# A change to a kernel

A Trainium2 kernel in Tile. Each change is traced through the code before it is run; then its result is given, and at the end why.

## The reference

~~~python
import numpy as np
import jax
import jax.numpy as jnp
def _softmax(x, axis=-1):
    return jax.nn.softmax(x, axis=axis)
def _gelu(x):
    return jax.nn.gelu(x, approximate=True)
def _silu(x):
    return jax.nn.silu(x)
def _sigmoid(x):
    return jax.nn.sigmoid(x)
def _layernorm(x, axis=-1, eps=1e-05):
    m = jnp.mean(x, axis=axis, keepdims=True)
    v = jnp.var(x, axis=axis, keepdims=True)
    return (x - m) / jnp.sqrt(v + eps)
def _scatter_add(tgt, idx, src, axis=0):
    return tgt.at[idx].add(src)
def _segment_sum(src, seg, n):
    return jax.ops.segment_sum(src, seg, n)
kernel_name = 'mk_recurrent_d1_jaxref_r2_63b9a3'
def setup_inputs(seed: int=0):
    np.random.seed(seed)
    _w = jnp.asarray
    def _L0_attn_setup():
        import jax, jax.numpy as jnp
        import numpy as np
        import math
        B, L, D, N = (8, 2048, 512, 16)
        key = jax.random.key(seed)
        k1, k2, k3, k4, k5, k6 = jax.random.split(key, 6)
        return {'x': jax.random.normal(k1, (B, L, D), dtype=jnp.float32), 'delta': jax.random.normal(k2, (D, N, 1), dtype=jnp.float32), 'alpha': jax.random.normal(k3, (D, N, 1), dtype=jnp.float32), 'beta': jax.random.normal(k4, (D, N, 1), dtype=jnp.float32), 'gamma': jax.random.normal(k5, (D, N), dtype=jnp.float32), 'omega': jax.random.normal(k6, (D,), dtype=jnp.float32)}
    _L0_attn_in = _L0_attn_setup()
    def _L0_ffn_setup():
        import jax, jax.numpy as jnp
        import numpy as np
        D_MODEL = 512
        NUM_EXPERTS = 8
        TOP_K = 2
        key = jax.random.key(seed)
        ks = jax.random.split(key, 5)
        scale = 1.0 / np.sqrt(D_MODEL)
        x = jax.random.normal(ks[0], (4, 1024, D_MODEL), dtype=jnp.float32)
        We = jax.random.uniform(ks[1], (NUM_EXPERTS, D_MODEL, D_MODEL), jnp.float32, -scale, scale)
        be = jax.random.uniform(ks[2], (NUM_EXPERTS, D_MODEL), jnp.float32, -scale, scale)
        Wg = jax.random.uniform(ks[3], (NUM_EXPERTS, D_MODEL), jnp.float32, -scale, scale)
        bg = jax.random.uniform(ks[4], (NUM_EXPERTS,), jnp.float32, -scale, scale)
        return {'x': x, 'We': We, 'be': be, 'Wg': Wg, 'bg': bg}
    _L0_ffn_in = _L0_ffn_setup()
    _d = {'L0_attn_x': _L0_attn_in['x'], 'L0_attn_delta': _L0_attn_in['delta'], 'L0_attn_alpha': _L0_attn_in['alpha'], 'L0_attn_beta': _L0_attn_in['beta'], 'L0_attn_gamma': _L0_attn_in['gamma'], 'L0_attn_omega': _L0_attn_in['omega'], 'L0_ffn_We': _L0_ffn_in['We'], 'L0_ffn_be': _L0_ffn_in['be'], 'L0_ffn_Wg': _L0_ffn_in['Wg'], 'L0_ffn_bg': _L0_ffn_in['bg']}
    _x0 = _d['L0_attn_x']
    _d['L0_attn_x'] = jax.random.normal(jax.random.fold_in(jax.random.key(seed), 1), (2, 4096, 512), dtype=_x0.dtype)
    del _x0
    return _d
def reference(L0_attn_x, L0_attn_delta, L0_attn_alpha, L0_attn_beta, L0_attn_gamma, L0_attn_omega, L0_ffn_We, L0_ffn_be, L0_ffn_Wg, L0_ffn_bg):
    def _L0_attn_ref(x, delta, alpha, beta, gamma, omega):
        import jax, jax.numpy as jnp
        import numpy as np
        import math
        B, L, D, N = (8, 2048, 512, 16)
        b, l, d = x.shape
        n_state = gamma.shape[-1]
        scale = math.sqrt(1.0 / n_state)
        residual = x * omega
        xt = jnp.swapaxes(x, -1, -2)
        p = jax.nn.sigmoid(delta)
        a = jax.nn.sigmoid(alpha)
        q = 1.0 - p * a
        t = jnp.arange(l, dtype=x.dtype)
        vander = t[None, None, :] * jnp.log(q)
        kernel = p * beta * jnp.exp(vander)
        k = jnp.einsum('dnl,dn->dl', kernel, gamma * scale)
        n_fft = 2 * l
        k_f = jnp.fft.rfft(k, n=n_fft)
        x_f = jnp.fft.rfft(xt, n=n_fft)
        out = jnp.fft.irfft(x_f * k_f, n=n_fft)[..., :l]
        return jnp.swapaxes(out, -1, -2) + residual
    def _L0_ffn_ref(x, We, be, Wg, bg):
        import jax, jax.numpy as jnp
        import numpy as np
        D_MODEL = 512
        NUM_EXPERTS = 8
        TOP_K = 2
        B, S, D = x.shape
        xf = x.reshape(-1, D)
        gate_logits = xf @ Wg.T + bg
        topk_vals, topk_idx = jax.lax.top_k(gate_logits, TOP_K)
        gate_w = jax.nn.softmax(topk_vals, axis=-1)
        all_out = jnp.einsum('nd,ehd->neh', xf, We) + be
        sel = jnp.take_along_axis(all_out, topk_idx[:, :, None], axis=1)
        out = jnp.sum(sel * gate_w[:, :, None], axis=1)
        return out.reshape(B, S, D)
    x = L0_attn_x
    xn = _layernorm(x, axis=-1)
    s = _L0_attn_ref(xn, L0_attn_delta, L0_attn_alpha, L0_attn_beta, L0_attn_gamma, L0_attn_omega)
    g = _silu(_L0_ffn_ref(xn, L0_ffn_We, L0_ffn_be, L0_ffn_Wg, L0_ffn_bg))
    x = x + s * g
    return x
_drawn_inputs = setup_inputs
def setup_inputs(seed=0):
    import zlib
    import numpy as np
    out = dict(_drawn_inputs(seed))
    spreads = {}
    factors = {'L0_ffn_be': 4.592}
    for name, (base, spread) in spreads.items():
        noise = np.random.default_rng([zlib.crc32(name.encode()), seed]).standard_normal(out[name].shape)
        drawn = base * np.exp(spread * noise) if base else spread * noise
        out[name] = jnp.asarray(drawn.astype(out[name].dtype))
    for name, factor in factors.items():
        out[name] = (out[name] * factor).astype(out[name].dtype)
    return out
~~~

## The kernel

This version passes the check below. Lines that stand in the diff are not repeated here, as marked.

~~~python
from contextlib import ExitStack
import concourse.bass as bass
import concourse.tile as tile
from concourse import mybir
# ... lines 5 to 15 stand in the diff
    tc: tile.TileContext,
    x: bass.AP,
    x_rev: bass.AP,
    params: bass.AP,
    omega: bass.AP,
    w_e: bass.AP,
    b_e: bass.AP,
    w_g: bass.AP,
    b_g: bass.AP,
    out: bass.AP,
# ... lines 26 to 78 stand in the diff
            nc.vector.tensor_mul(q, pa[:, 0, :], pa[:, 1, :])
            nc.vector.tensor_scalar(q, q, -1.0, 1.0, ALU.mult, ALU.add)
            nc.scalar.activation(lnq, q, AF.Ln)
            nc.vector.tensor_mul(coef, pa[:, 0, :], par[:, 2, :])
            nc.vector.scalar_tensor_tensor(
                coef, par[:, 3, :], float(N) ** -0.5, coef, ALU.mult, ALU.mult
            )
            kp = su.tile([P, KD, 2 * P], FP)
            nc.gpsimd.memset(kp, 0.0)
            for dt in range(KD):
                k = kp[:, dt, P - 1 : 2 * P - 1]
                for n in range(N):
                    i = G + dt * N + n
                    e = su2.tile([P, P], FP)
                    nc.scalar.activation(e, steps[:, 0:P], AF.Exp, scale=lnq[:, i : i + 1])
                    nc.vector.scalar_tensor_tensor(
                        k, e, coef[:, i : i + 1], k, ALU.mult, ALU.add
                    )
                nc.vector.tensor_add(k[:, 0:1], k[:, 0:1], om[:, dt : dt + 1])
            nc.sync.dma_start(out=k_dram.rearrange("(dt p) m -> p dt m", p=P), in_=kp)
            own = su.tile([P, GD], FP)
            nc.gpsimd.memset(own, 1.0)
            nc.gpsimd.affine_select(
                out=own, in_=own, compare_op=ALU.is_ge, fill=0.0,
                base=0, pattern=[[-N, GD]], channel_multiplier=1,
            )
            nc.gpsimd.affine_select(
                out=own, in_=own, compare_op=ALU.is_ge, fill=0.0,
                base=N - 1, pattern=[[N, GD]], channel_multiplier=-1,
            )
            nc.vector.tensor_mul(
                coef_m,
# ... lines 111 to 153 stand in the diff
            nc.gpsimd.memset(a[:, :, :, 0:1], 0.0)
# ... lines 155 to 161 stand in the diff
                in_=bass.AP(src.tensor, src.offset, [[1, P], [2 * P, GD], [1, P]]),
            )
            powers = small.tile([P, P + 1], FP)
            nc.scalar.activation(powers, steps, AF.Exp, scale=lnq[:, g : g + 1])
            pw = ps_w.tile([P, P], FP)
            nc.tensor.transpose(pw, powers[:, 0:P], ident)
            w = work.tile([P, P], FP)
            nc.vector.tensor_copy(w, pw)
# ... lines 170 to 176 stand in the diff
                add[:, :, :, 1:CB],
# ... lines 178 to 184 stand in the diff
            s = work.tile([P, GD * C], FP)
            nc.vector.tensor_tensor_scan(
# ... lines 187 to 302 stand in the diff
):
    import numpy as np
    import concourse.bacc as bacc
    from concourse.bass_utils import run_bass_kernel_spmd
    x = np.asarray(L0_attn_x)
    B, L, D = x.shape
    N = np.asarray(L0_attn_gamma).shape[-1]
    NE = np.asarray(L0_ffn_We).shape[0]
    C, KD = B * L // P, D // P
    def two_layouts(a):
        a = np.asarray(a).reshape(D, N)
# ... lines 314 to 330 stand in the diff
    arrays = {f"in_{k}": np.ascontiguousarray(a) for k, a in arrays.items()}
    nc = bacc.Bacc("TRN2", target_bir_lowering=False, num_devices=1)
    args = [
# ... lines 334 to 340 stand in the diff
    return r.results[0]["out_0"].reshape(B, L, D)
~~~

## The check

Each version is built for the chip and then run in the instruction-level simulator with its race detector on. The run must end, and the outputs must be finite and agree with the reference within bounds. A version can fail by a data race, a semaphore race, a deadlock, NaN or inf, wrong values, a read of memory that it has not written, or a refusal by the build. The simulator fills memory that was never written with NaN and refuses most reads of bytes that still belong to an earlier tile. Tile gives a tile its slot at its first write; tiles of one tag take their slots in the order in which the code first writes them, while other ready work may be reordered; a deadlock over slots is found when the kernel is built. The race detector takes semaphore waits and drains, with what follows from them, as order. Queue order serves between TensorE's matmuls and transposes, except in the row-tile case below; on another engine it does not order a compute instruction's write after an earlier compute instruction's read, whatever the distance. It also counts as data races, when nothing orders them, two engines on one PSUM bank and 32-partition quadrant, reads included; two matmuls from different row tiles of one tiling mode into one bank and quadrant; and two Pool instructions in which different Q7 cores both read or both write the same 16 partitions, the cores being counted from each operand's start partition. A wait on an engine's compute instruction covers its earlier compute instructions. Most reads of SBUF or PSUM bytes last written under another tensor's name are refused, padding included.

## Change 1, to the kernel above

~~~diff
--- before.py
+++ after.py
@@ -5,11 +5,16 @@
 from concourse.masks import make_identity
 from concourse._compat import with_exitstack
 FP = mybir.dt.float32
+BF = mybir.dt.bfloat16
 U32 = mybir.dt.uint32
+I32 = mybir.dt.int32
 AF = mybir.ActivationFunctionType
 ALU = mybir.AluOpType
+AX = mybir.AxisListType
 P = 128
 EPS = 1e-5
+SX = 4
+NOWHERE = float(1 << 20)
 @with_exitstack
 def tile_ssm_then_moe(
     ctx: ExitStack,
@@ -26,53 +31,65 @@
     n_batch: int,
 ):
     nc = tc.nc
-    C, _, D = x.shape
+    C, _, D = x_rev.shape
+    T = C * P
     NE = w_e.shape[0]
     KD = D // P
     N = params.shape[2] * P // (2 * D)
     GD = P // N
     G = D // GD
     CB = C // n_batch
-    HALF = NE // 2
+    NT = C + NE - 1
+    QD = D // 4
+    GQ = QD // GD
     PSUM = bass.MemoryType.PSUM
     const = ctx.enter_context(tc.tile_pool(name="const", bufs=1))
-    psum_stats = ctx.enter_context(tc.tile_pool(name="psum_stats", bufs=1, space=PSUM))
     dram = ctx.enter_context(tc.tile_pool(name="dram", bufs=1, space=bass.MemoryType.DRAM))
-    xs = const.tile([P, D, C], FP)
-    w_lo = const.tile([P, HALF, KD, D], FP)
+    k_dram = dram.tile([D, 2 * P], FP)
+    s_dram = dram.tile([T, D + SX], FP)
+    y_dram = dram.tile([NT * P, D], FP)
     ident = const.tile([P, P], FP)
-    be_sb = const.tile([NE, D], FP)
-    wg_sb = const.tile([P, KD, NE], FP)
-    gate_c = const.tile([P, 2, NE], FP)
-    mean_rstd = psum_stats.tile([P, 2, C], FP)
-    k_dram = dram.tile([D, 2 * P], FP)
+    x_idx = [const.tile([P, NT], U32, name=f"x_idx{r}") for r in range(2)]
+    y_idx = const.tile([P, NT], U32)
+    o_idx = const.tile([P, NT], U32)
+    e_idx = [const.tile([P, NT], I32, name=f"e_idx{r}") for r in range(2)]
     make_identity(nc, ident)
-    nc.gpsimd.iota(
-        gate_c[:, 1, :], pattern=[[1, NE]], base=0, channel_multiplier=0,
-        allow_small_or_imprecise_dtypes=True,
-    )
+    def bc(ap, *shape):
+        return ap.to_broadcast(list(shape))
     with ExitStack() as ab:
         abc = ab.enter_context(tc.tile_pool(name="ab_const", bufs=1))
-        ld = ab.enter_context(tc.tile_pool(name="ab_load", bufs=4))
-        small = ab.enter_context(tc.tile_pool(name="ab_small", bufs=3))
+        ps_l = ab.enter_context(tc.tile_pool(name="ps_l", bufs=1, space=PSUM))
+        quarters = ab.enter_context(tc.tile_pool(name="quarters", bufs=5))
+        xs = [quarters.tile([P, QD, C], FP, tag="q", name=f"xs{i}") for i in range(4)]
         steps = abc.tile([P, P + 1], FP)
         carry = abc.tile([P, GD * n_batch, CB], FP)
-        flip = abc.tile([P, P], FP)
         eps = abc.tile([P, 1], FP)
         lnq = abc.tile([P, 2 * G], FP)
         coef = abc.tile([P, 2 * G], FP)
         coef_m = abc.tile([P, G, GD], FP)
-        stats = abc.tile([P, 2, C], FP)
+        stats = abc.tile([P, C, 4], FP)
+        wg_sb = abc.tile([P, KD, NE], FP)
+        gate_b = abc.tile([P, NE], FP)
+        flip = abc.tile([P, P], FP)
+        lg = ps_l.tile([P, C, NE], FP)
         nc.gpsimd.iota(
             steps, pattern=[[1, P + 1]], base=0, channel_multiplier=0,
             allow_small_or_imprecise_dtypes=True,
         )
         nc.gpsimd.memset(eps, EPS)
-        with tc.tile_pool(name="setup", bufs=1) as su, tc.tile_pool(name="setup2", bufs=3) as su2:
+        with ExitStack() as ph0:
+            su = ph0.enter_context(tc.tile_pool(name="setup", bufs=1))
+            su2 = ph0.enter_context(tc.tile_pool(name="setup2", bufs=2))
+            ld = ph0.enter_context(tc.tile_pool(name="x_load", bufs=2))
+            small = ph0.enter_context(tc.tile_pool(name="small", bufs=2))
+            xtp = ph0.enter_context(tc.tile_pool(name="xnT", bufs=2))
+            ps_t = ph0.enter_context(tc.tile_pool(name="ps_t", bufs=3, space=PSUM))
             par = su.tile([P, 4, 2 * G], FP)
             om = su.tile([P, KD], FP)
             nc.sync.dma_start(out=par, in_=params)
             nc.sync.dma_start(out=om, in_=omega)
+            nc.sync.dma_start(out=wg_sb, in_=w_g)
+            nc.sync.dma_start(out=gate_b, in_=b_g.to_broadcast([P, NE]))
             pa = su.tile([P, 2, 2 * G], FP)
             q = su.tile([P, 2 * G], FP)
             nc.scalar.activation(pa, par[:, 0:2, :], AF.Sigmoid)
@@ -111,43 +128,196 @@
                 own.unsqueeze(1).to_broadcast([P, G, GD]),
                 coef[:, 0:G].unsqueeze(2).to_broadcast([P, G, GD]),
             )
-        nc.gpsimd.memset(carry, 1.0)
-        nc.gpsimd.memset(carry[:, :, 0:1], 0.0)
-        nc.gpsimd.memset(flip, 0.0)
+            nc.gpsimd.memset(carry, 1.0)
+            nc.gpsimd.memset(carry[:, :, 0:1], 0.0)
+            nc.gpsimd.memset(flip, 0.0)
+            nc.gpsimd.affine_select(
+                out=flip, in_=flip, compare_op=ALU.not_equal, fill=1.0,
+                base=1 - P, pattern=[[1, P]], channel_multiplier=1,
+            )
+            LC = 4
+            for c in range(0, C, LC):
+                xt = ld.tile([P, LC, D], FP, tag="ld")
+                nc.sync.dma_start(out=xt, in_=x_rev[c : c + LC].rearrange("c p d -> p c d"))
+                st = small.tile([P, LC, 6], FP)
+                mv = small.tile([P, LC, 2], FP)
+                for i in range(LC):
+                    nc.vector.bn_stats(st[:, i, :], xt[:, i, :])
+                    nc.vector.bn_aggr(mv[:, i, :], st[:, i, :])
+                rstd = stats[:, c : c + LC, 3]
+                nc.vector.tensor_copy(stats[:, c : c + LC, 2], mv[:, :, 0])
+                nc.scalar.activation(rstd, mv[:, :, 1], AF.Sqrt, bias=eps)
+                nc.vector.reciprocal(rstd, rstd)
+                for i in range(LC):
+                    nc.vector.tensor_scalar(
+                        xt[:, i, :], xt[:, i, :], stats[:, c + i, 2:3], stats[:, c + i, 3:4],
+                        ALU.subtract, ALU.mult,
+                    )
+                    for qi in range(4):
+                        nc.gpsimd.tensor_copy(
+                            xs[qi][:, :, c + i], xt[:, i, qi * QD : (qi + 1) * QD]
+                        )
+                    pt = ps_t.tile([P, KD, P], FP)
+                    for k in range(KD):
+                        nc.tensor.transpose(pt[:, k, :], xt[:, i, k * P : (k + 1) * P], ident)
+                    xnT = xtp.tile([P, KD, P], FP)
+                    nc.scalar.copy(xnT, pt)
+                    for k in range(KD):
+                        nc.tensor.matmul(
+                            lg[:, c + i, :], xnT[:, k, :], wg_sb[:, k, :],
+                            start=k == 0, stop=k == KD - 1,
+                        )
+        rt = ab.enter_context(tc.tile_pool(name="route", bufs=1))
+        rt2 = ab.enter_context(tc.tile_pool(name="route2", bufs=2))
+        def rtile(name, shape=None, dt=FP):
+            return rt.tile(shape or [P, C, NE], dt, name=name)
+        iota_e = rtile("iota_e", [P, NE])
+        iota_s = rtile("iota_s", [P, P], BF)
+        iota_f = rtile("iota_f", [P, P])
+        mask = rtile("mask", [P, NE, C])
+        tri = rtile("tri", [P, P])
+        ones = rtile("ones", [P, P])
+        back = rtile("back", [P, 1])
+        nc.gpsimd.iota(
+            iota_e, pattern=[[1, NE]], base=-NE, channel_multiplier=0,
+            allow_small_or_imprecise_dtypes=True,
+        )
+        nc.gpsimd.iota(
+            iota_f, pattern=[[1, P]], base=0, channel_multiplier=0,
+            allow_small_or_imprecise_dtypes=True,
+        )
+        nc.gpsimd.tensor_copy(iota_s, iota_f)
+        nc.gpsimd.iota(
+            back, pattern=[[1, 1]], base=P - 1, channel_multiplier=-1,
+            allow_small_or_imprecise_dtypes=True,
+        )
+        nc.gpsimd.memset(mask, 1.0)
+        nc.gpsimd.memset(mask[:, :, 0:1], 0.0)
+        nc.gpsimd.memset(ones, 1.0)
+        nc.gpsimd.memset(tri, 1.0)
         nc.gpsimd.affine_select(
-            out=flip, in_=flip, compare_op=ALU.not_equal, fill=1.0,
-            base=1 - P, pattern=[[1, P]], channel_multiplier=1,
+            out=tri, in_=tri, compare_op=ALU.is_gt, fill=0.0,
+            base=0, pattern=[[1, P]], channel_multiplier=-1,
         )
-        LC = 2
-        for c in range(0, C, LC):
-            xt = ld.tile([P, LC, D], FP, tag="ld")
-            nc.sync.dma_start(out=xt, in_=x_rev[c : c + LC].rearrange("c p d -> p c d"))
-            st = small.tile([P, LC, 6], FP)
-            mv = small.tile([P, LC, 2], FP)
-            for i in range(LC):
-                nc.vector.bn_stats(st[:, i, :], xt[:, i, :])
-                nc.vector.bn_aggr(mv[:, i, :], st[:, i, :])
-            rstd = stats[:, 1, c : c + LC]
-            nc.vector.tensor_copy(stats[:, 0, c : c + LC], mv[:, :, 0])
-            nc.scalar.activation(rstd, mv[:, :, 1], AF.Sqrt, bias=eps)
-            nc.vector.reciprocal(rstd, rstd)
-            for i in range(LC):
+        logits = rtile("logits")
+        ohs = [rtile("oh0"), rtile("oh1")]
+        tmp = rtile("tmp")
+        tmp2 = logits
+        tops = [rtile("top0", [P, C]), rtile("top1", [P, C])]
+        first = rtile("first", [P, C])
+        lo = [rtile(f"lo{r}", [P, C]) for r in range(2)]
+        hi = [rtile(f"hi{r}", [P, C]) for r in range(2)]
+        i32 = rtile("i32", [P, 2, C], I32)
+        te = rtile("te", [P, 5, NE])
+        te_i = rtile("te_i", [P, NE], I32)
+        ef = rtile("ef", [P, 2, NT])
+        ts = rtile("ts", [P, 4, NT])
+        def top2():
+            nc.vector.tensor_add(logits, lg, bc(gate_b.unsqueeze(1), P, C, NE))
+            for r in range(2):
+                top, oh = tops[r], ohs[r]
+                nc.vector.tensor_reduce(top, logits, AX.X, ALU.max)
+                nc.vector.tensor_tensor(
+                    oh, logits, bc(top.unsqueeze(2), P, C, NE), ALU.is_equal
+                )
+                nc.vector.scalar_tensor_tensor(
+                    tmp, oh, -float(NE), bc(iota_e.unsqueeze(1), P, C, NE), ALU.mult, ALU.add
+                )
+                nc.vector.tensor_reduce(first, tmp, AX.X, ALU.min)
+                nc.vector.tensor_scalar(first, first, float(NE), None, ALU.add)
+                nc.vector.tensor_tensor(
+                    oh, bc(iota_e.unsqueeze(1), P, C, NE), bc(first.unsqueeze(2), P, C, NE),
+                    ALU.is_equal,
+                )
+                if r == 0:
+                    nc.vector.scalar_tensor_tensor(
+                        logits, oh, -3.0e38, logits, ALU.mult, ALU.add
+                    )
+            nc.vector.tensor_sub(first, tops[0], tops[1])
+            nc.scalar.activation(stats[:, :, 0], first, AF.Sigmoid)
+            nc.scalar.activation(stats[:, :, 1], first, AF.Sigmoid, scale=-1.0)
+        def positions(r, ps_r):
+            oh = ohs[r]
+            flat = oh.rearrange("p c e -> p (c e)")
+            pre = ps_r.tile([P, C, NE], FP, tag="rt", name=f"pre{r}")
+            tot = ps_r.tile([P, C, NE], FP, tag="tot", name=f"tot{r}")
+            nc.tensor.matmul(tot.rearrange("p c e -> p (c e)"), ones, flat, start=True, stop=True)
+            nc.tensor.matmul(pre.rearrange("p c e -> p (c e)"), tri, flat, start=True, stop=True)
+            by_e = tmp.rearrange("p c e -> p (c e)").rearrange("p (e c) -> p e c", e=NE)
+            upto = tmp2.rearrange("p c e -> p (c e)").rearrange("p (e c) -> p e c", e=NE)
+            nc.vector.tensor_copy(by_e, tot.rearrange("p c e -> p e c"))
+            nc.vector.tensor_tensor_scan(
+                upto.rearrange("p e c -> p (e c)"), mask.rearrange("p e c -> p (e c)"),
+                by_e.rearrange("p e c -> p (e c)"), 0.0, ALU.mult, ALU.add,
+            )
+            n_t, ends, starts, one = (te[:, i, :] for i in range(4))
+            nc.vector.tensor_scalar(te_i, upto[:, :, C - 1], float(P - 1), None, ALU.add)
+            nc.vector.tensor_scalar(te_i, te_i, 7, None, ALU.arith_shift_right)
+            nc.vector.tensor_copy(n_t, te_i)
+            nc.vector.memset(one, 1.0)
+            nc.vector.tensor_tensor_scan(ends, one, n_t, 0.0, ALU.mult, ALU.add)
+            nc.vector.tensor_sub(starts, ends, n_t)
+            nc.vector.tensor_scalar(starts, starts, float(P), None, ALU.mult)
+            nc.vector.memset(ef[:, 0, :], 0.0)
+            for e in range(NE - 1):
+                nc.vector.scalar_tensor_tensor(
+                    ef[:, 0, :], iota_f[:, 0:NT], ends[:, e : e + 1], ef[:, 0, :],
+                    ALU.is_ge, ALU.add,
+                )
+            nc.vector.tensor_copy(e_idx[r], ef[:, 0, :])
+            nc.vector.tensor_sub(upto, upto, by_e)
+            nc.vector.tensor_add(upto, upto, bc(starts.unsqueeze(2), P, NE, C))
+            nc.vector.tensor_add(tmp, pre, upto.rearrange("p e c -> p c e"))
+            nc.vector.tensor_mul(tmp, tmp, oh)
+            nc.vector.tensor_reduce(first, tmp, AX.X, ALU.add)
+            nc.vector.tensor_copy(i32[:, 0, :], first)
+            nc.vector.tensor_scalar(i32[:, 1, :], i32[:, 0, :], 127, None, ALU.bitwise_and)
+            nc.vector.tensor_copy(lo[r], i32[:, 1, :])
+            nc.vector.tensor_scalar(i32[:, 1, :], i32[:, 0, :], 7, None, ALU.arith_shift_right)
+            nc.vector.tensor_copy(hi[r], i32[:, 1, :])
+        def table_step(r, c, tab):
+            at = rt2.tile([P, P], BF, tag="at")
+            nc.vector.tensor_scalar(at, iota_s, lo[r][:, c : c + 1], None, ALU.is_equal)
+            nf = 2 if r == 0 else 4
+            val = rt2.tile([P, 4, NT], BF, tag="val")
+            vals = [float(c + 1), back, hi[0][:, c : c + 1], lo[0][:, c : c + 1]]
+            for f in range(nf):
                 nc.vector.tensor_scalar(
-                    xs[:, :, c + i], xt[:, i, :], stats[:, 0, c + i : c + i + 1],
-                    stats[:, 1, c + i : c + i + 1], ALU.subtract, ALU.mult,
-                )
-        nc.tensor.matmul(
-            mean_rstd.rearrange("p s c -> p (s c)"), flip, stats.rearrange("p s c -> p (s c)"),
-            start=True, stop=True,
-        )
-        nc.sync.dma_start(out=be_sb, in_=b_e)
-        nc.sync.dma_start(out=wg_sb, in_=w_g)
-        nc.sync.dma_start(out=gate_c[:, 0, :], in_=b_g.to_broadcast([P, NE]))
+                    val[:, f, :], iota_s[:, 0:NT], hi[r][:, c : c + 1], vals[f],
+                    ALU.is_equal, ALU.mult,
+                )
+            nc.tensor.matmul(
+                tab[:, 0:nf, :].rearrange("p f j -> p (f j)"), at,
+                val[:, 0:nf, :].rearrange("p f j -> p (f j)"), start=c == 0, stop=c == C - 1,
+            )
+        def table_end(r, tab):
+            nf = 2 if r == 0 else 4
+            nc.vector.tensor_copy(ts[:, 0:nf, :], tab[:, 0:nf, :])
+            row, none = ef[:, 0, :], ef[:, 1, :]
+            nc.vector.scalar_tensor_tensor(
+                row, ts[:, 0, :], float(P), ts[:, 1, :], ALU.mult, ALU.add
+            )
+            nc.vector.tensor_scalar(
+                x_idx[r], row, float(-P), 0.0, ALU.add, ALU.max
+            )
+            if r == 1:
+                nc.vector.scalar_tensor_tensor(
+                    y_idx, ts[:, 2, :], float(P), ts[:, 3, :], ALU.mult, ALU.add
+                )
+                nc.vector.tensor_scalar(
+                    none, ts[:, 0, :], 0.0, NOWHERE + P, ALU.is_equal, ALU.mult
+                )
+                nc.vector.scalar_tensor_tensor(
+                    o_idx, row, float(-P), none, ALU.add, ALU.add
+                )
+        ldk = ab.enter_context(tc.tile_pool(name="toep", bufs=2))
+        small = ab.enter_context(tc.tile_pool(name="ab_small", bufs=2))
         state = ab.enter_context(tc.tile_pool(name="state", bufs=1))
         work = ab.enter_context(tc.tile_pool(name="ab_work", bufs=2))
-        ps_w = ab.enter_context(tc.tile_pool(name="ps_w", bufs=2, space=PSUM))
+        ps_w = ab.enter_context(tc.tile_pool(name="ps_w", bufs=1, space=PSUM))
         ps_h = ab.enter_context(tc.tile_pool(name="ps_h", bufs=2, space=PSUM))
         ps_y = ab.enter_context(tc.tile_pool(name="ps_y", bufs=2, space=PSUM))
+        ps_r = ab.enter_context(tc.tile_pool(name="ps_r", bufs=1, space=PSUM))
         adds = []
         for i in range(2):
             a = state.tile([P, GD, n_batch, CB], FP, name=f"add{i}")
@@ -155,7 +325,8 @@
             adds.append(a)
         def states(g):
             chans = slice(g * GD, (g + 1) * GD)
-            toep = ld.tile([P, GD, P], FP, tag="ld")
+            here = slice(g % GQ * GD, (g % GQ + 1) * GD)
+            toep = ldk.tile([P, GD, P], FP, tag="toep")
             src = k_dram[chans, 0:P]
             nc.sync.dma_start(
                 out=toep,
@@ -170,7 +341,7 @@
             ph = ps_h.tile([P, GD, n_batch, CB], FP)
             nc.tensor.matmul(
                 ph.rearrange("p d b c -> p (d b c)"), w,
-                xs[:, chans, :].rearrange("p d c -> p (d c)"), start=True, stop=True,
+                xs[g // GQ][:, here, :].rearrange("p d c -> p (d c)"), start=True, stop=True,
             )
             add = adds[g % 2]
             nc.vector.tensor_mul(
@@ -178,7 +349,7 @@
                 ph[:, :, :, 0 : CB - 1],
                 coef_m[:, g, :].unsqueeze(2).unsqueeze(3).to_broadcast([P, GD, n_batch, CB - 1]),
             )
-            decay = work.tile([P, GD * C], FP)
+            decay = work.tile([P, GD * C], FP, bufs=1)
             nc.scalar.activation(
                 decay, carry.rearrange("p s c -> p (s c)"), AF.Copy, scale=powers[:, P : P + 1]
             )
@@ -187,116 +358,185 @@
                 s, decay, add.rearrange("p d b c -> p (d b c)"), 0.0, ALU.mult, ALU.add
             )
             return toep, powers, s
-        def outputs(g, toep, powers, s):
+        def outputs(g, sq, toep, powers, s):
             py = ps_y.tile([P, GD, C], FP)
             nc.tensor.matmul(
                 py.rearrange("p d c -> p (d c)"), powers[:, 1 : P + 1], s, start=True, stop=False
             )
+            at = g % GQ * GD
             for i in range(GD):
                 nc.tensor.matmul(
-                    py[:, i, :], toep[:, i, :], xs[:, g * GD + i, :], start=False, stop=i == GD - 1
-                )
-            nc.scalar.copy(xs[:, g * GD : (g + 1) * GD, :], py)
+                    py[:, i, :], toep[:, i, :], xs[g // GQ][:, at + i, :],
+                    start=False, stop=i == GD - 1,
+                )
+            nc.scalar.copy(sq[:, :, at : at + GD].rearrange("p c d -> p d c"), py)
+        def keep_stats():
+            ps = ps_r.tile([P, C, 4], FP, tag="rt", name="ps_stats")
+            nc.tensor.matmul(
+                ps.rearrange("p c v -> p (c v)"), flip, stats.rearrange("p c v -> p (c v)"),
+                start=True, stop=True,
+            )
+            sf = tmp.rearrange("p c e -> p (c e)")[:, 0 : 4 * C].rearrange("p (c v) -> p c v", v=4)
+            nc.vector.tensor_copy(sf, ps)
+            nc.sync.dma_start(
+                out=s_dram[:, D : D + 4].rearrange("(c p) v -> p c v", p=P), in_=sf
+            )
+        todo = []
+        tabs = {}
+        def open_table(r):
+            tabs[r] = ps_r.tile([P, 4, NT], FP, tag="tot", name=f"tab{r}")
+        todo.append([top2])
+        todo.append([lambda: positions(0, ps_r)])
+        todo.append([keep_stats])
+        todo.append([lambda: open_table(0)])
+        for c in range(0, C, 4):
+            todo.append([lambda c=c, i=i: table_step(0, c + i, tabs[0]) for i in range(4)])
+        todo.append([lambda: table_end(0, tabs[0])])
+        todo.append([lambda: positions(1, ps_r)])
+        todo.append([lambda: open_table(1)])
+        for c in range(0, C, 4):
+            todo.append([lambda c=c, i=i: table_step(1, c + i, tabs[1]) for i in range(4)])
+        todo.append([lambda: table_end(1, tabs[1])])
         held = states(0)
+        sq = None
         for g in range(G):
+            if g % GQ == 0:
+                sq = quarters.tile([P, C, QD], FP, tag="q", name=f"sq{g // GQ}")
             ahead = states(g + 1) if g + 1 < G else None
-            outputs(g, *held)
+            if todo:
+                for f in todo.pop(0):
+                    f()
+            outputs(g, sq, *held)
             held = ahead
-            if g >= G // 2 and g % 8 == 0:
-                e = (g - G // 2) // 8
-                nc.sync.dma_start(out=w_lo[:, e], in_=w_e[e].rearrange("(k p) h -> p k h", p=P))
+            if g % GQ == GQ - 1:
+                qi = g // GQ
+                nc.sync.dma_start(
+                    out=s_dram[:, qi * QD : (qi + 1) * QD].rearrange("(c p) d -> p c d", p=P),
+                    in_=sq,
+                )
+        while todo:
+            for f in todo.pop(0):
+                f()
     with ExitStack() as cc:
-        wpool = cc.enter_context(tc.tile_pool(name="w_hi", bufs=1))
-        cp = cc.enter_context(tc.tile_pool(name="c_pool", bufs=2))
-        c1 = cc.enter_context(tc.tile_pool(name="c_one", bufs=1))
+        wp = cc.enter_context(tc.tile_pool(name="w", bufs=1, reuse_waits="tile"))
+        gp = cc.enter_context(tc.tile_pool(name="gathered", bufs=3, reuse_waits="tile"))
+        xp = cc.enter_context(tc.tile_pool(name="xnT", bufs=2, reuse_waits="tile"))
+        yp = cc.enter_context(tc.tile_pool(name="y", bufs=3, reuse_waits="tile"))
+        sp = cc.enter_context(tc.tile_pool(name="sm", bufs=4, reuse_waits="tile"))
+        ps_t = cc.enter_context(tc.tile_pool(name="ps_t2", bufs=2, space=PSUM))
         ps_e = cc.enter_context(tc.tile_pool(name="ps_e", bufs=4, space=PSUM))
-        ps_t = cc.enter_context(tc.tile_pool(name="ps_t", bufs=1, space=PSUM))
-        ps_g = cc.enter_context(tc.tile_pool(name="ps_g", bufs=1, space=PSUM))
-        ps_s = cc.enter_context(tc.tile_pool(name="ps_s", bufs=1, space=PSUM))
-        w_hi = wpool.tile([P, NE - HALF, KD, D], FP)
-        for e in range(HALF, NE):
-            nc.sync.dma_start(
-                out=w_hi[:, e - HALF], in_=w_e[e].rearrange("(k p) h -> p k h", p=P)
-            )
-        def load(c):
-            xt = cp.tile([P, D], FP, tag="x")
-            nc.sync.dma_start(out=xt, in_=x[c])
-            return xt
-        def prepare(c, xt):
-            acc = cp.tile([P, D], FP, tag="acc")
-            nc.vector.tensor_scalar(
-                acc, xt, mean_rstd[:, 0, c : c + 1], mean_rstd[:, 1, c : c + 1],
-                ALU.subtract, ALU.mult,
-            )
+        w_sb = wp.tile([P, NE, KD, D], FP)
+        be_sb = wp.tile([P, NE, D], FP)
+        eps2 = wp.tile([P, 1], FP)
+        nc.vector.memset(eps2, EPS)
+        nc.sync.dma_start(out=be_sb, in_=b_e.to_broadcast([P, NE, D]))
+        for e in range(NE):
+            nc.sync.dma_start(out=w_sb[:, e], in_=w_e[e].rearrange("(k p) h -> p k h", p=P))
+        def gather(to, of, idx):
+            nc.gpsimd.indirect_dma_start(
+                out=to, out_offset=None, in_=of,
+                in_offset=bass.IndirectOffsetOnAxis(ap=idx, axis=0),
+            )
+        held_e = {}
+        def experts_of(r, j, engine):
+            n = 4
+            key = (r, j // n, engine)
+            if key not in held_e:
+                j0 = j // n * n
+                j1 = min(j0 + n, NT)
+                _, held_e[key] = nc.values_load_multi_w_load_instructions(
+                    e_idx[r][0:1, j0:j1], engines=[engine], min_val=0, max_val=NE - 1,
+                    skip_runtime_bounds_check_because="a count of NE - 1 comparisons",
+                )
+            return held_e[key][j % n]
+        def fetch(r, j):
+            xg = gp.tile([P, D], FP, tag="xg")
+            gather(xg, x, x_idx[r][:, j : j + 1])
+            if r == 0:
+                return (xg,)
+            sg = gp.tile([P, D + SX], FP, tag="sg")
+            gather(sg, s_dram[:, :], x_idx[r][:, j : j + 1])
+            return xg, sg
+        def fetch_first(j):
+            yg = gp.tile([P, D], FP, tag="yg")
+            gather(yg, y_dram[:, :], y_idx[:, j : j + 1])
+            return yg
+        def prepare(r, j, got):
+            xg = got[0]
+            if r == 0:
+                sm = sp.tile([P, 12], FP, tag="sm")
+                nc.vector.bn_stats(sm[:, 0:6], xg)
+                nc.vector.bn_aggr(sm[:, 6:8], sm[:, 0:6])
+                nc.scalar.activation(sm[:, 8:9], sm[:, 7:8], AF.Sqrt, bias=eps2)
+                nc.vector.reciprocal(sm[:, 8:9], sm[:, 8:9])
+                mean, rstd = sm[:, 6:7], sm[:, 8:9]
+            else:
+                mean, rstd = got[1][:, D + 2 : D + 3], got[1][:, D + 3 : D + 4]
+            xn = xp.tile([P, D], FP, tag="xn")
+            nc.vector.tensor_scalar(xn, xg, mean, rstd, ALU.subtract, ALU.mult)
             pt = ps_t.tile([P, KD, P], FP)
             for k in range(KD):
-                nc.tensor.transpose(pt[:, k, :], acc[:, k * P : (k + 1) * P], ident)
-            xnT = cp.tile([P, KD, P], FP)
+                nc.tensor.transpose(pt[:, k, :], xn[:, k * P : (k + 1) * P], ident)
+            xnT = xp.tile([P, KD, P], FP, tag="xnT")
             nc.scalar.copy(xnT, pt)
-            pg = ps_g.tile([P, P], FP, tag="pg")
+            return xnT
+        def expert(r, j, xnT):
+            e = experts_of(r, j, mybir.EngineType.PE)
+            pe = ps_e.tile([P, D], FP, tag="pe")
             for k in range(KD):
                 nc.tensor.matmul(
-                    pg[:, 0:NE], xnT[:, k, :], wg_sb[:, k, :], start=k == 0, stop=k == KD - 1
-                )
-            sm = cp.tile([P, 8, 8], FP, tag="sm")
-            logits, top, best, diff, pick1, pick2 = (sm[:, i, :] for i in range(6))
-            idx = sm[:, 6, :].bitcast(U32)
-            wts = sm[:, 7, :]
-            nc.vector.tensor_add(logits, pg[:, 0:NE], gate_c[:, 0, :])
-            nc.vector.max(top, logits)
-            nc.vector.max_index(idx, top, logits)
-            nc.vector.tensor_copy(best[:, 0:2], idx[:, 0:2])
-            nc.vector.tensor_sub(diff[:, 0:1], top[:, 0:1], top[:, 1:2])
-            nc.scalar.activation(diff[:, 1:2], diff[:, 0:1], AF.Sigmoid)
-            nc.scalar.activation(diff[:, 2:3], diff[:, 0:1], AF.Sigmoid, scale=-1.0)
-            nc.vector.tensor_scalar(
-                pick1, gate_c[:, 1, :], best[:, 0:1], diff[:, 1:2], ALU.is_equal, ALU.mult
-            )
-            nc.vector.tensor_scalar(
-                pick2, gate_c[:, 1, :], best[:, 1:2], diff[:, 2:3], ALU.is_equal, ALU.mult
-            )
-            nc.vector.tensor_add(wts, pick1, pick2)
-            return xt, acc, xnT, wts
-        def expert(e, xnT):
-            we = w_lo[:, e] if e < HALF else w_hi[:, e - HALF]
-            pe = ps_e.tile([P, D], FP, tag="pe")
-            for k in range(KD):
-                nc.tensor.matmul(pe, xnT[:, k, :], we[:, k, :], start=k == 0, stop=k == KD - 1)
+                    pe, xnT[:, k, :], w_sb[:, bass.ds(e, 1), k, :].rearrange("p e d -> p (e d)"),
+                    start=k == 0, stop=k == KD - 1,
+                )
             return pe
-        def bias(wts):
-            pg = ps_g.tile([P, P], FP, tag="pg")
-            nc.tensor.transpose(pg[0:NE, :], wts, ident)
-            wT = c1.tile([NE, P], FP)
-            nc.scalar.copy(wT, pg[0:NE, :])
-            pe = ps_e.tile([P, D], FP, tag="pe")
-            nc.tensor.matmul(pe, wT, be_sb, start=True, stop=True)
-            return pe
-        xt = load(0)
-        ready = prepare(0, xt)
-        xt = load(1)
-        for c in range(C):
-            x_c, acc, xnT, wts = ready
-            for e in range(NE):
-                pe = expert(e, xnT)
-                if e == 0:
-                    nc.scalar.activation(acc, pe, AF.Copy, scale=wts[:, 0:1])
-                else:
-                    nc.vector.scalar_tensor_tensor(
-                        acc, pe, wts[:, e : e + 1], acc, ALU.mult, ALU.add
-                    )
-                if e == 3:
-                    pb = bias(wts)
-                    nc.vector.tensor_add(acc, acc, pb)
-                if e == 5 and c + 1 < C:
-                    ready = prepare(c + 1, xt)
-            sig = ps_s.tile([P, D], FP)
-            nc.scalar.activation(sig, acc, AF.Sigmoid)
-            nc.vector.tensor_mul(acc, acc, sig)
-            nc.vector.tensor_mul(acc, acc, xs[:, :, c])
-            nc.vector.tensor_add(acc, acc, x_c)
-            nc.sync.dma_start(out=out[c], in_=acc)
-            if c + 2 < C:
-                xt = load(c + 2)
+        def finish(r, j, got, yg, pe):
+            e = experts_of(r, j, mybir.EngineType.DVE)
+            be = be_sb[:, bass.ds(e, 1), :].rearrange("p e d -> p (e d)")
+            if r == 0:
+                y = yp.tile([P, D], FP, tag="y")
+                nc.vector.tensor_add(y, pe, be)
+                nc.sync.dma_start(out=y_dram[j * P : (j + 1) * P, :], in_=y)
+                return
+            xg, sg = got
+            w1, w2 = sg[:, D : D + 1], sg[:, D + 1 : D + 2]
+            y = yp.tile([P, D], FP, tag="y")
+            nc.scalar.activation(y, yg, AF.Copy, scale=w1)
+            nc.vector.scalar_tensor_tensor(y, be, w2, y, ALU.mult, ALU.add)
+            nc.vector.scalar_tensor_tensor(y, pe, w2, y, ALU.mult, ALU.add)
+            g = yp.tile([P, D], FP, tag="g")
+            nc.scalar.activation(g, y, AF.Silu)
+            nc.vector.tensor_mul(g, g, sg[:, 0:D])
+            o = yp.tile([P, D], FP, tag="o")
+            nc.vector.tensor_add(o, g, xg)
+            put = nc.gpsimd.indirect_dma_start(
+                out=out, out_offset=bass.IndirectOffsetOnAxis(ap=o_idx[:, j : j + 1], axis=0),
+                in_=o, in_offset=None, bounds_check=T - 1, oob_is_err=False,
+            )
+            for before in puts:
+                tc.declare_no_dep(
+                    put.ins, before.ins, reason="each token has one slot: other rows"
+                )
+            puts.append(put)
+        puts = []
+        work_list = [(r, j) for r in range(2) for j in range(NT)]
+        AHEAD = 2
+        fetched = {}
+        first = {}
+        ready = {}
+        for i in range(AHEAD):
+            fetched[i] = fetch(*work_list[i])
+        ready[0] = prepare(*work_list[0], fetched[0])
+        for i, (r, j) in enumerate(work_list):
+            if i + AHEAD < len(work_list):
+                fetched[i + AHEAD] = fetch(*work_list[i + AHEAD])
+            if r == 1:
+                for jj in range(j, min(j + AHEAD + 1, NT)):
+                    if jj not in first:
+                        first[jj] = fetch_first(jj)
+            if i + 1 < len(work_list):
+                ready[i + 1] = prepare(*work_list[i + 1], fetched[i + 1])
+            pe = expert(r, j, ready.pop(i))
+            finish(r, j, fetched.pop(i), first.get(j) if r == 1 else None, pe)
 def kernel(
     L0_attn_x, L0_attn_delta, L0_attn_alpha, L0_attn_beta, L0_attn_gamma, L0_attn_omega,
     L0_ffn_We, L0_ffn_be, L0_ffn_Wg, L0_ffn_bg,
@@ -314,17 +554,16 @@
         by_state = a.reshape(D * N // P, P).T
         by_channel = a.reshape(KD, P, N).transpose(1, 0, 2).reshape(P, KD * N)
         return np.concatenate([by_state, by_channel], axis=1)
-    chunks = x.reshape(C, P, D)
     arrays = {
-        "x": chunks,
-        "x_rev": chunks[:, ::-1, :],
+        "x": x.reshape(C * P, D),
+        "x_rev": x.reshape(C, P, D)[:, ::-1, :],
         "params": np.stack(
             [two_layouts(a) for a in (L0_attn_delta, L0_attn_alpha, L0_attn_beta, L0_attn_gamma)],
             axis=1,
         ),
         "omega": np.asarray(L0_attn_omega).reshape(KD, P).T,
         "w_e": np.asarray(L0_ffn_We).transpose(0, 2, 1),
-        "b_e": np.asarray(L0_ffn_be),
+        "b_e": np.asarray(L0_ffn_be).reshape(1, NE, D),
         "w_g": np.asarray(L0_ffn_Wg).T.reshape(KD, P, NE).transpose(1, 0, 2),
         "b_g": np.asarray(L0_ffn_bg).reshape(1, NE),
     }
@@ -334,7 +573,7 @@
         nc.dram_tensor(k, a.shape, mybir.dt.from_np(a.dtype), kind="ExternalInput").ap()
         for k, a in arrays.items()
     ]
-    args.append(nc.dram_tensor("out_0", (C, P, D), FP, kind="ExternalOutput").ap())
+    args.append(nc.dram_tensor("out_0", (C * P, D), FP, kind="ExternalOutput").ap())
     with tile.TileContext(nc) as tc:
         tile_ssm_then_moe(tc, *args, n_batch=B)
     r = run_bass_kernel_spmd(nc, [arrays], core_ids=[0])
~~~

### Trace

1. The diff, hunk by hunk.
 - Constants BF, I32, AX, SX=4, NOWHERE=2^20.
 - Shapes: C=64, T=8192, NT=71, QD=128, GQ=16. DRAM tiles `s_dram` [8192,516] and `y_dram` [9088,512]; index tiles in `const`.
 - `xs` becomes four quarters in tag "q" (bufs=5). `stats` is [P,C,4]; `lg` takes one PSUM bank.
 - Load loop: LC=4, Pool copies into `xs`, gate logits on TensorE.
 - Routing: `top2`, `positions`, `table_step`, `table_end`.
 - SSM loop: `toep`, `decay`, `sq`, stats flip, `todo`.
 - Expert phase: gathers, register-selected weights, two rounds, scatter to `out`.
 - Host: x flat, `b_e` [1,NE,D], flat output.

2. SBUF in the SSM phase is close to the limit, so it is added in bytes with 32-byte padding.
 - `const`: 512+576+288+288+576 = 2240.
 - ab_const: 544+2048+32+512+512+2048+1024+128+32+512 = 7392.
 - quarters: 5×32768 = 163840. Base: 173472.
 - route: 32+256+512+2048+512+512+32+2048+4096+2048+512+256+512+512+512+160+32+576+1152 = 16320.
 - route2: 1664. toep: 8192. powers: 1088. adds: 4096. work: 1024+2048+4096 = 7168.
 - Total 212000. The Trainium skill (SBUF page) gives 224−16 = 208 KiB, 212992 bytes. It fits by less than 1 KiB, and `bufs=1` on `decay` is what makes it fit.
 - Setup: 173472+7744+1024+16384+256+4096 = 202976, fits. Expert phase: 65536+16384+32+18528+8192+18432+256+2240, about 127 KiB.

3. PSUM banks. Setup: lg 1 + ps_t 3. SSM: 1+1+2+2 plus tags "rt" and "tot" = 8 exactly. Experts: 2+4. Every tile is at most 2048 bytes. It fits.

4. `lg` accumulation. Each chunk's k=0 uses start and clears the bank's bits. Does that harm another chunk? Groups run one after another on TensorE and are ordered through the one tile. A finished chunk's data stays, because only bits are cleared (PSUM page of the Trainium skill). The transposes write other banks. Closed.

5. Slots of tag "q". xs0..3 are first written in order by `for qi in range(4)` at c=0. sq0 takes slot five. sq1 is first written in outputs(16). xs0's last reader is outputs(15), since states(16) already uses xs[1]. sq2 is written at g=32, after xs1's last read in outputs(31). sq3 follows the same way. No cycle. `toep`, `powers` and `s` have two live (held and ahead) with bufs=2, and states(g+2) follows outputs(g).

6. `top2`. iota_e = e−8. Maxima give e−16, in −16..−9; the others stay in −8..−1. The min plus 8 gives e−8 of the first maximum, which matches iota_e, so `oh` is one-hot. The mask −3e38 stays finite. The weights are sigmoid(±(top0−top1)), equal to the two-way softmax. `tmp2 = logits` is reused as scratch only in `positions`, after both rounds of picks.

7. `positions`. tri keeps j−p>0, so `pre` counts earlier partitions. `tot` is the column count. The scan with mask 0 at c=0 restarts per expert. n_t = (n+127)>>7. Sum of ceilings ≤ 64+7 = 71 = NT, so no overflow. starts = (ends−n_t)×128. The expert of tile j counts ends[0..6] ≤ j, so it is at most 7.
 Does `by_e`, a view of `tmp`, get clobbered? `tensor_sub(upto, upto, by_e)` precedes the write `tensor_add(tmp, pre, ...)`. Closed. DVE instructions have at most one PSUM tensor input here.

8. Tables. `at` and `val` are bf16: values c+1≤64, back≤127, hi≤70, lo≤127, all exact. Each slot has one token, so accumulation over 64 chunks into fp32 is exact. start falls at c=0 only, and no other group uses that bank. Tag "tot" goes tot0, tab0, tot1, tab1; tag "rt" goes pre0, ps_stats, pre1. Each predecessor's last reader comes earlier in `todo`. With nf=2 only val[:,0:2] is read, and it is written. `todo` has 40 entries against 64 groups, so it empties at g=39.

9. Index meaning. Partition p of x_rev is token c·128+127−p. row−P = c·128+back is the same. Empty slots give x_idx = max(−128,0) = 0, y_idx = 0, and o_idx = −128+2^20+128 = 2^20, above T−1, so dropped by `bounds_check` with `oob_is_err=False`.

10. `keep_stats`. All four stats columns are written: 2 and 3 in the load loop, 0 and 1 by `top2` in the previous todo entry. flip restores natural order. `sf` is a view of `tmp`, read by a DMA before positions(1) overwrites it; Tile tracks that write after read. s_dram columns 0..511 come from sq and 512..515 from sf, so the gather reads no unwritten byte.

11. Expert-phase liveness. At i, fetch(i+2) comes before finish(i), so xg and sg have three live with bufs=3; yg holds j, j+1, j+2, also three. xnT has two live with bufs=2. No slot cycle shows.

12. DRAM order. The first `fetch_first` is at i=71, after finish of i=70 issued the last y_dram write; y_dram is a Tile tile, so the gather waits for every earlier write. Even an unused tile j writes its 128 rows, so row 0 and all others exist.

13. `declare_no_dep` between the `out` scatters. Can two write one row? Each token has one position in round 1, and empty slots are dropped, so rows are disjoint and nothing else touches `out`. The duplicate-index warning of the DMA page of the Trainium skill does not apply, because no kept index repeats. How finely the detector sees a scatter is not shown; with actual rows there is no overlap. Reuse of `o` still waits for its own scatter.

14. Dynamic operands. e_idx row 0 is loaded per engine, PE for the matmul and DVE for `be`. The value lies within 0..7, and the selected row lies inside w_sb and be_sb, both loaded whole. The partition dimension stays dim 0. Register lifetime is four values per group, renewed by `key`.

15. Values. Round 0 stores pe+be. Round 1 forms w1·y0+w2·(be+pe), Silu, times s, plus raw xg, which is the reference. Silu is among the functions listed by the Trainium skill. `prepare` in round 1 takes mean and rstd from columns 514 and 515, matching stats order 2 and 3.

16. Pool work. The new memsets, iotas and copies all start at partition 0, so each Q7 core meets its own partitions. DMA readers get Tile waits.

17. Weighing. No fault found on any traced path. The riskiest new access is the set of unordered scatters to `out`, closed by the o_idx arithmetic: one slot per token and 2^20 for empties. Next is the SBUF margin of less than 1 KiB. Residual doubt lies in builder signatures and register loads not visible here. The forecast is a pass.

Verdict before the run: it passes the check (chance of passing: 77 in 100).

### Result

The version passed the check. It also gave the right result on a Trainium2 chip.

## Why change 1 passed

A near version produced NaN or inf:

~~~text
NonfiniteError: s_dram_61 has 512 nan elements, 0.7692307692307693% of the runs that the gather moves
~~~

From that version to this one:

~~~diff
--- before.py
+++ after.py
@@ -14,5 +14,5 @@
 P = 128
 EPS = 1e-5
-SX = 8
+SX = 4
 NOWHERE = float(1 << 20)
 @with_exitstack
@@ -457,7 +457,9 @@
             sg = gp.tile([P, D + SX], FP, tag="sg")
             gather(sg, s_dram[:, :], x_idx[r][:, j : j + 1])
+            return xg, sg
+        def fetch_first(j):
             yg = gp.tile([P, D], FP, tag="yg")
             gather(yg, y_dram[:, :], y_idx[:, j : j + 1])
-            return xg, sg, yg
+            return yg
         def prepare(r, j, got):
             xg = got[0]
@@ -488,5 +490,5 @@
                 )
             return pe
-        def finish(r, j, got, pe):
+        def finish(r, j, got, yg, pe):
             e = experts_of(r, j, mybir.EngineType.DVE)
             be = be_sb[:, bass.ds(e, 1), :].rearrange("p e d -> p (e d)")
@@ -496,5 +498,5 @@
                 nc.sync.dma_start(out=y_dram[j * P : (j + 1) * P, :], in_=y)
                 return
-            xg, sg, yg = got
+            xg, sg = got
             w1, w2 = sg[:, D : D + 1], sg[:, D + 1 : D + 2]
             y = yp.tile([P, D], FP, tag="y")
@@ -520,4 +522,5 @@
         AHEAD = 2
         fetched = {}
+        first = {}
         ready = {}
         for i in range(AHEAD):
@@ -527,8 +530,12 @@
             if i + AHEAD < len(work_list):
                 fetched[i + AHEAD] = fetch(*work_list[i + AHEAD])
+            if r == 1:
+                for jj in range(j, min(j + AHEAD + 1, NT)):
+                    if jj not in first:
+                        first[jj] = fetch_first(jj)
             if i + 1 < len(work_list):
                 ready[i + 1] = prepare(*work_list[i + 1], fetched[i + 1])
             pe = expert(r, j, ready.pop(i))
-            finish(r, j, fetched.pop(i), pe)
+            finish(r, j, fetched.pop(i), first.get(j) if r == 1 else None, pe)
 def kernel(
     L0_attn_x, L0_attn_delta, L0_attn_alpha, L0_attn_beta, L0_attn_gamma, L0_attn_omega,
~~~

The place most easily broken is what the round 1 gathers read. `s_dram` is declared `[T, D + SX]`. Its only writers are the `sq` DMAs, columns 0 to 511, and `keep_stats`, which fills `D : D + 4`. With `SX = 4` the row has 516 columns, all written.

The near version had `SX = 8`, so 520 columns with four never written. A gather of 128 rows then carries 128×4 = 512 NaN elements of 66560, exactly the message's 0.769%. The deciding rule comes from the check and the message: never-written memory holds NaN, and a gather that moves it is refused, even though `finish` reads no column past `D + 3`.

The other differing lines move the `y_dram` gather. In the near version `fetch` for round 1, slot 0 ran at i=69, before `finish` had issued the writes of tiles 69 and 70. By the code, such a gather could miss rows that `y_idx` names. No run shows this: the `s_dram` gather stands before the `y_dram` gather in that `fetch` and stopped the run. Here `fetch_first` starts at i=71, after all 71 tile writes are issued, and Tile tracks the dependency.

The `out` scatters are safe without mutual order: each token has one slot, and empty slots carry 2^20, dropped by `bounds_check=T - 1`.

The trace in hindsight. The forecast was right. Step 10 decided it: all 516 columns of `s_dram` are written, which is just what the near version lacked. Step 12 closed the second difference, with `fetch_first` beginning at i=71 after the last `y_dram` write. Step 10 has one false detail: `top2` is not the `todo` entry just before `keep_stats` but two before it, with `positions(0, ps_r)` between them. Columns 0 and 1 of `stats` are still written first, so its conclusion stands. The space sums recount to 212000 bytes of about 208 KiB, and `todo` to 40 entries. The pass settles the open doubts of steps 13 and 17: the scatter's granularity in the detector, the register loads and the builder signatures. The ranking put the scatters and the space margin above the gathered padding, though the near run failed on the padding.

To carry over. When a change gathers whole rows from a DRAM scratch tile, compare the declared row width with the columns its writers fill, padding included. When gathers are prefetched across a round boundary, check that the last write of the earlier round is issued before the first gather that reads what that round writes.
